# A change to a kernel

A Trainium2 kernel in raw Bass. Each change is traced through the code before it is run; then its result is given, and at the end why.

## The inputs

From the reference program:

~~~python
kernel_name = 'mk_early_fusion_d1_tok_img768_r4_ad33c6'
~~~

The reference program's inputs, by name, type and shape:

~~~text
x: float32 [4, 3, 64, 64]
txt: float32 [4, 128, 192]
L0_tok_W0: float32 [64, 48]
L0_tok_b0: float32 [64]
L0_tok_W1: float32 [64, 192]
L0_tok_b1: float32 [64]
L0_tok_W2: float32 [64, 768]
L0_tok_b2: float32 [64]
L0_tok_Wf: float32 [192, 192]
L0_tok_bf: float32 [192]
L0_tok_idx0: int32 [4096]
L0_tok_idx1: int32 [1024]
L0_tok_idx2: int32 [256]
L0_attn_in_proj_w: float32 [384, 192]
L0_attn_conv_w: float32 [192, 1, 4]
L0_attn_conv_b: float32 [192]
L0_attn_dt_w: float32 [192, 192]
L0_attn_dt_b: float32 [192]
L0_attn_B_w: float32 [16, 192]
L0_attn_C_w: float32 [16, 192]
L0_attn_A_log: float32 [192, 16]
L0_attn_D_param: float32 [192]
L0_attn_out_w: float32 [192, 192]
L0_attn_ln_g: float32 [192]
L0_attn_ln_b: float32 [192]
L0_ffn_Wr: float32 [8, 192]
L0_ffn_Wi: float32 [8, 768, 192]
L0_ffn_bi: float32 [8, 768]
L0_ffn_Wo: float32 [8, 192, 768]
L0_ffn_bo: float32 [8, 192]
~~~

## The kernel

This version passes the check below. Parts that the changes do not touch are left out, as marked.

~~~python
from contextlib import ExitStack
import concourse.bass as bass
import numpy as np
from concourse import mybir
F32 = mybir.dt.float32
BF16 = mybir.dt.bfloat16
I32 = mybir.dt.int32
U32 = mybir.dt.uint32
ALU = mybir.AluOpType
ACT = mybir.ActivationFunctionType
AX_X = mybir.AxisListType.X
P = 128
NB = 4
C = 192
CB = C - P
NJ = 3
L = NJ * P
NT = NJ * NB
EMB = 64
GROUP = 16
PATCH = [3, 12, 48]
N_IMG = 256
G0, G1, G2 = 32, 8, 2
S = 16
K = 4
U = 2 * L
E = 8
F = 768
FC = F // P
FH = F // 2
# ... lines 31 to 44 stand in the diff
C_NEG = C_ROW + 2 * S
C_E8 = C_NEG + 2
C_M12 = C_E8 + E
C_MASK = C_M12 + NT
C_IOTA = C_MASK + E * NT
# ... lines 50 to 56 stand in the diff
    c = np.zeros((P, N_CST), np.float32)
    c[:, C_ID:C_ID + P] = np.eye(P)
    c[:, C_UP:C_UP + P] = np.triu(np.ones((P, P)), 1)
    for pair in range(2):
        for part in range(3):
            for s in range(S):
                c[64 * pair + S * part + s, C_ROW + S * pair + s] = 1
        c[64 * pair + S:64 * pair + 3 * S, C_NEG] = -1
        c[64 * pair + 2 * S:64 * pair + 3 * S, C_NEG + 1] = -1
# ... lines 66 to 69 left out
    j, b = np.divmod(np.arange(NT), NB)
    for k in range(TOPK):
# ... lines 72 to 77 stand in the diff
    lo = np.floor(pos).astype(int)
    hi = np.minimum(lo + 1, n_in - 1)
    m = np.zeros((n_in, N_IMG), np.float32)
    m[lo, np.arange(N_IMG)] += 1 - (pos - lo)
    m[hi, np.arange(N_IMG)] += pos - lo
    out = np.zeros((copies, n_in, copies, N_IMG), np.float32)
# ... lines 84 to 86 left out
def build(nc, d, out):
    with ExitStack() as ctx:
        def sb(name, shape, dt=F32):
            return ctx.enter_context(nc.sbuf_tensor(name, shape, dt))
        def sem(name):
            return ctx.enter_context(nc.semaphore(name))
        cst = sb("cst", [P, N_CST])
        gidx = sb("gidx", [P, G0 + G1 + G2], I32)
        chan = sb("chan", [P, 2, N_CH])
        ln_gb = sb("ln_gb", [P, 2, C])
        b12 = sb("b12", [P, 1])
        b0 = sb("b0", [EMB, 1])
        ip_a = sb("ip_a", [P, 2 * C])
        ip_b = sb("ip_b", [CB, 2 * C])
        dw = sb("dw", [P, 2, C])
        bc = sb("bc", [P, 2, 2, 64])
        ow = sb("ow", [P, 2, C])
        wr = sb("wr", [P, 2, E])
        bo = sb("bo", [P, C])
        w_all = sb("w_all", [P, E * W_E])
# ... lines 107 to 109 left out
        u_cm = sb("u_cm", [P, 6 * L])
        z_cm = sb("z_cm", [P, 6 * L])
        dt_cm = sb("dt_cm", [P, 6 * L])
        dtu_cm = sb("dtu_cm", [P, 6 * L])
        y_cm = sb("y_cm", [P, W_E])
        decay = sb("decay", [P, 2, 2, L])
        drive = sb("drive", [P, 2, L])
        state = sb("state", [P, 2, L])
        hc = sb("hc", [P, 2, L])
        pick = sb("pick", [P, 3, S, P], BF16)
        b_parts = sb("b_parts", [P, 2, L], BF16)
        c_parts = sb("c_parts", [P, 2, L], BF16)
        a_neg = sb("a_neg", [P, 2, S])
# ... lines 123 to 131 left out
        first = sb("first", [P, E])
        tok_in = sb("tok_in", [P, MT], I32)
# ... lines 134 to 159 stand in the diff
        def halves(t):
            return t.rearrange("p (a c) -> p a c", a=2)
        drives = [drive[:, :, :], halves(w_all[:, scan_w:scan_w + U])]
# ... lines 163 to 168 stand in the diff
        def table(parts, *dims):
            nonlocal used
# ... lines 171 to 174 left out
            t = free[0][0:parts, used:used + size]
# ... lines 176 to 212 left out
        ps = ctx.enter_context(nc.psum_tensor("ps", [P, 8, 512], F32))
        def q3(t):
            return t.rearrange("p (q n) -> p q n", q=6)
        u3, z3, dt3, dtu3, y3 = (q3(t[:, 0:6 * L]) for t in (u_cm, z_cm, dt_cm, dtu_cm, y_cm))
        x3 = q3(x_cm[:, :])
        ident = cst[:, C_ID:C_ID + P]
        x_dram = nc.dram_tensor("x_dram", [NTOK, CW], F32, kind="Internal").ap()
        y_dram = nc.dram_tensor("y_dram", [TOPK * NTOK + P, C], F32, kind="Internal").ap()
# ... lines 221 to 226 stand in the diff
        gath0 = [sem("gath0_0"), sem("gath0_1")]
        dve_set = sem("dve_set")
        rearr = sem("rearr")
        pe_tok = sem("pe_tok")
        ev_tok = sem("ev_tok")
        h_ready = sem("h_ready")
        ln_step = sem("ln_step")
        std_rdy = sem("std_rdy")
        rstd_rdy = sem("rstd_rdy")
# ... lines 236 to 254 stand in the diff
        c_copied = sem("c_copied")
        driven = sem("driven")
# ... lines 257 to 289 left out
        y_sent = sem("y_sent")
# ... lines 291 to 304 stand in the diff
        def expert_loop(eng, step):
# ... lines 306 to 316 left out
        T_T1, T_T2, T_L12, T_UP = 1, 2, 3, 4
        V_T1, V_T2, V_L12, V_UP = 1, 3, 4, 6
# ... lines 319 to 326 left out
        def _(sp):
# ... lines 328 to 342 stand in the diff
                sp.dma_start(w_all[:, W_E * e:W_E * e + W_E], d["w_all"][:, W_E * e:W_E * e + W_E]).then_inc(ld_exp, 16)
            for j in range(NJ):
                sp.wait_ge(xf_rdy, j + 1)
                for c0, c1, src in ((0, C, 0), (C, CW, P)):
                    sp.dma_start(x_dram.rearrange("(b j p) c -> j p b c", b=NB, j=NJ)[j, :, :, c0:c1],
                                 xf[:, NB * j:NB * j + NB, src:C]).then_inc(x_sent, 16)
            sp.wait_ge(y_sent, 16 * MT)
# ... lines 350 to 353 left out
            for j in range(NJ):
                sp.wait_ge(summed_up, 2 * (j + 1))
                sp.dma_start(out.rearrange("b (j p) c -> j p b c", j=NJ)[j], h_tok[:, j, :, :]).then_inc(out_st, 16)
            sp.wait_ge(out_st, 16 * NJ)
        @block.gpsimd
        def _(pool):
# ... lines 360 to 369 left out
            pool.wait_ge(ld_mix, 16 * N_MIX)
            pool.wait_ge(xn_ready, NJ)
            for j in range(NJ):
                nc.gpsimd.tensor_tensor(h_tok[:, j, :, :], h_tok[:, j, :, :],
                                        ln_gb[:, 1:2, :].to_broadcast([P, NB, C]), ALU.add).then_inc(hb_rdy, 1)
            def state_output(n, s, p):
                at = s + S * n
                pool.wait_ge(scanned, s + (S * n + 3))
                pool.wait_ge(c_copied, s + (S * n + 1))
                if is_at_least(at, 2):
                    pool.wait_ge(summed, at - 1)
                nc.gpsimd.tensor_tensor(hcs[p], states[p], c_sb[p], ALU.mult).then_inc(hc_rdy, 1)
# ... lines 382 to 388 left out
            for k in range(TOPK):
# ... lines 390 to 392 left out
                nc.gpsimd.tensor_tensor(what[:, k, :, 1, :], at_hi[:, k, :, :],
                                        gate[:, k, :].rearrange("p (t o) -> p t o", o=1).to_broadcast([P, NT, MT]),
                                        ALU.mult).then_inc(whats, 1)
            pool.wait_ge(route, ROUTE_TOKENS)
            pool.wait_ge(x_sent, 16 * 2 * NJ)
# ... lines 398 to 402 left out
            for i in range(MT):
# ... lines 404 to 409 left out
                pool.indirect_dma_start(y_dram, bass.IndirectOffsetOnAxis(
# ... lines 411 to 442 stand in the diff
                for b in range(NB):
                    mm = nc.tensor.transpose(ps[0:48, 0, P * b:P * b + P],
# ... lines 445 to 455 stand in the diff
                                          start=False, stop=True)
                mm.then_inc(pe_tok, 1)
# ... lines 458 to 518 stand in the diff
                    pe.wait_ge(driven, at - 1)
                for i in range(2):
                    mm = nc.tensor.matmul(ps[:, 2 * p + i, 0:L],
                                          pick[:, US[n], bass.ds(s, 1), :].rearrange("p o c -> p (o c)"),
                                          b_parts[:, i, :], start=True, stop=True)
                mm.then_inc(b_wide, 1)
            def spread_c(n, s):
                at = s + S * n
                if is_at_least(at, 1):
                    pe.wait_ge(c_copied, at)
# ... lines 529 to 561 left out
            for j in range(NJ):
                for b in range(NB):
                    o = ps[:, 2 * j + b // 2, 256 * (b % 2):256 * (b % 2) + C]
                    hb = 64 * (b // 2)
# ... lines 566 to 658 left out
                down(i, p)
# ... lines 660 to 683 stand in the diff
                    r0[:, 192 * jt:192 * jt + 192].rearrange("p (b k c) -> p k b c", b=NB, k=GROUP),
                    g0[:, GROUP * jt:GROUP * jt + GROUP, :].rearrange("p k (b c) -> p k b c", b=NB),
                    ACT.Copy).then_inc(rearr, 1)
# ... lines 687 to 742 stand in the diff
                act.wait_ge(scanned, s + (S * n + 1))
                nc.scalar.activation(decay[:, p, :, 1:L], unit(dt3, US[n], 1, L - 1), ACT.Exp,
                                     scale=a_neg[:, g, bass.ds(s, 1)]).then_inc(decay_rdy, 1)
            def copy_c(n, s, p):
                at = s + S * n
                act.wait_ge(c_wide, s + (S * n + 1))
# ... lines 749 to 756 stand in the diff
                with act.Fori(1, S // 2) as m:
                    for p in range(2):
# ... lines 759 to 765 stand in the diff
                act.wait_ge(xft_ps, j + 1)
                if j == 2:
                    act.wait_ge(logit_ps, 1)
                nc.scalar.activation(xft_a[j % 2], ps[:, 6, :], ACT.Copy).then_inc(xft_rdy, 1)
                nc.scalar.activation(xft_b[j % 2], ps[0:CB, 7, :], ACT.Copy).then_inc(xft_rdy, 1)
            def logits(j):
                act.wait_ge(logit_ps, j + 1)
                nc.scalar.activation(logit[:, NB * j:NB * j + NB, :],
                                     ps[:, 2 * j, 0:NB * E].rearrange("p (t e) -> p t e", t=NB), ACT.Copy).then_inc(logit_rdy, 1)
# ... lines 775 to 785 left out
            nc.scalar.activation(gtmp[:, 0, :], gtmp[:, 0, :], ACT.Exp).then_inc(gate_e, 1)
            act.wait_ge(gt_ps, 1)
            nc.scalar.activation(gate_t, ps[:, 7, 0:NJ * P], ACT.Copy).then_inc(gt_rdy, 1)
# ... lines 789 to 799 left out
            def expert_tile(i, q):
# ... lines 801 to 806 left out
                nc.scalar.activation(y_out[:, p, :], ps[:, 6 + p, 0:C], ACT.Copy,
                                     scale=gate_s[:, bass.ds(i, 1)]).then_inc(y_rdy, 1)
            expert_loop(act, expert_tile)
        @block.vector
        def _(dve):
            v = nc.vector
            dve.wait_ge(ld_cst, 16)
# ... lines 814 to 822 left out
            v.memset(ycat_lo[EMB:EMB + 1, :], 1.0).then_inc(dve_set, 1)
            v.memset(x3[:, :, 0:K - 1], 0.0).then_inc(dve_set, 1)
# ... lines 825 to 836 left out
            def inverse(norm, j, n):
                dve.wait_ge(std_rdy, n + 1)
                t = slice(NB * j, NB * j + NB)
                v.reciprocal(rstd[:, norm, t], std[:, norm, t]).then_inc(rstd_rdy, 1)
# ... lines 841 to 847 stand in the diff
                    dve.wait_ge(ev_tok, V_UP + 3 * n)
                means(0, j, h_tok[:, j, :, :])
                inverse(0, j, n)
# ... lines 851 to 910 stand in the diff
                if is_at_least(at, 2):
                    dve.wait_ge(scanned, at + 1)
                v.tensor_tensor(drives[p], unit(dtu3, US[n]), bank2(2 * p), ALU.mult).then_inc(driven, 1)
            def scan_step(n, s, p):
                at = s + S * n
                dve.wait_ge(driven, s + (S * n + 1))
                dve.wait_ge(decay_rdy, s + (S * n + 1))
                if is_at_least(at, 2):
                    dve.wait_ge(hc_rdy, at - 1)
                v.tensor_tensor_scan(states[p].rearrange("p a c -> p (a c)"),
                                     decay[:, p, :, :].rearrange("p a c -> p (a c)"),
                                     drives[p].rearrange("p a c -> p (a c)"), 0.0,
                                     ALU.mult, ALU.add).then_inc(scanned, 1)
# ... lines 924 to 932 stand in the diff
                scan_step(n, s, p)
# ... lines 934 to 942 left out
            at = 0
            def step(ins):
# ... lines 945 to 947 left out
                dve.wait_ge(post, at)
# ... lines 949 to 982 left out
            dve.wait_ge(hb_rdy, NJ)
# ... lines 984 to 987 left out
            dve.wait_ge(post, at)
# ... lines 989 to 993 left out
            dve.wait_ge(post, at)
# ... lines 995 to 1000 left out
            dve.wait_ge(post, at)
# ... lines 1002 to 1079 left out
            def up_weights(i, p):
# ... lines 1081 to 1083 left out
                v.tensor_copy(w_now[p][:, 0:W_DN], w_all[:, bass.ds(e * W_E, W_DN)]).then_inc(up_rdy, 1)
# ... lines 1085 to 1112 left out
def kernel(**x):
# ... lines 1114 to 1125 left out
    def parts(w):
# ... lines 1127 to 1166 left out
~~~

## The check

Each version is built for the chip and then run in the instruction-level simulator with its race detector on. The run must end, and the outputs must be finite and agree with the reference within bounds. A version can fail by a data race, a semaphore race, a deadlock, NaN or inf, wrong values, a read of memory that it has not written, or a refusal by the build. The simulator fills memory that was never written with NaN and refuses most reads of bytes that still belong to an earlier tile. The race detector takes semaphore waits and drains, with what follows from them, as order. Queue order serves between TensorE's matmuls and transposes, except in the row-tile case below; on another engine it does not order a compute instruction's write after an earlier compute instruction's read, whatever the distance. It also counts as data races, when nothing orders them, two engines on one PSUM bank and 32-partition quadrant, reads included; two matmuls from different row tiles of one tiling mode into one bank and quadrant; and two Pool instructions in which different Q7 cores both read or both write the same 16 partitions, the cores being counted from each operand's start partition. A wait on an engine's compute instruction covers its earlier compute instructions. Most reads of SBUF or PSUM bytes last written under another tensor's name are refused, padding included.

## Change 1, to the kernel above

~~~diff
--- before.py
+++ after.py
@@ -31,14 +31,15 @@
 W_UA, W_UB, W_BI = 0, F, F + FH
 W_DN = W_BI + FC
 W_E = W_DN + FC * C + 2
+CHUNK = P + K - 1
 CW = C + CB
 TOPK = 2
 NTOK = NB * L
 NX = 4
 MT = (TOPK * NTOK + E * (P - 1)) // P
 EPS = 1e-5
-LOG1P = [0.9999999659255084, -0.4999944497632982, 0.33318121707353093, -0.2483539898720075, 0.19076880730853912,
-         -0.13602247612385465, 0.0775160866235987, -0.029074064606579537, 0.0051261021233726485]
+LOG1P_SCALE = 0.0051261021233726485
+LOG1P_PAIRS = [(-2.32946677, 0.4346165), (-0.08503787, 3.2738333), (-1.43055841, 2.7158022), (1.00917879, 1.1116931)]
 C_ID = 0
 C_UP = C_ID + P
 C_ROW = C_UP + P
@@ -50,7 +51,8 @@
 C_TOK = C_IOTA + P
 C_PAD = C_TOK + TOPK * NT
 C_EPS = C_PAD + 1
-N_CST = C_EPS + 1
+C_LOG = C_EPS + 1
+N_CST = C_LOG + len(LOG1P_PAIRS)
 H_W, H_CB, H_DTB, H_D, H_A = 0, 4, 5, 6, 7
 N_CH = H_A + S
 def constants():
@@ -72,6 +74,7 @@
         c[:, C_TOK + NT * k:C_TOK + NT * (k + 1)] = TOPK * (np.arange(P)[:, None] + L * b + P * j) + k + 1
     c[:, C_PAD] = TOPK * NTOK + np.arange(P) + 1
     c[:, C_EPS] = EPS
+    c[:, C_LOG:] = [a for a, _ in LOG1P_PAIRS]
     return c
 def interpolation(n_in, copies):
     pos = np.clip((np.arange(N_IMG) + 0.5) * (n_in / N_IMG) - 0.5, 0, n_in - 1)
@@ -134,26 +137,30 @@
         tok_out = sb("tok_out", [P, MT], I32)
         gate_s = sb("gate_s", [P, MT])
         texi = sb("texi", [1, MT], I32)
-        g0 = y_cm[:, 0:G0 * 12].rearrange("p (d r) -> p d r", d=G0)
-        g1 = y_cm[:, 384:768].rearrange("p (d r) -> p d r", d=G1)
-        g2 = y_cm[:, 768:1152].rearrange("p (d r) -> p d r", d=G2)
-        r0 = y_cm[:, 1152:1536]
-        r1 = y_cm[:, 1536:1920]
-        t0 = dt_cm[0:48, 0:1024]
-        t1 = dt_cm[0:96, 1024:1536]
-        t2 = dtu_cm[0:48, 0:1024]
-        y1 = dtu_cm[:, 1024:1152]
-        y2 = dtu_cm[0:64, 1152:1216]
-        i1 = u_cm[:, 0:512]
-        i2 = u_cm[0:64, 512:1536]
-        ycat_hi = decay[:, :, :, :].rearrange("p a b c -> p (a b c)")[:, 0:1024]
-        ycat_lo = dt_cm[0:EMB + 1, 1536:2048]
-        w2T = dtu_cm[0:PATCH[2], 1216:2240].rearrange("p (k e) -> p k e", k=GROUP)
-        hcf = hc[:, :, :].rearrange("p a c -> p (a c)")
-        w0T = hcf[0:PATCH[0] * GROUP, 0:EMB]
-        w1T = hcf[0:96, EMB:3 * EMB].rearrange("p (k e) -> p k e", k=2)
-        wf_hi = hcf[:, 192:384]
-        wf_lo = hcf[0:EMB + 1, 384:576]
+        taken = 0
+        def early(parts, n):
+            nonlocal taken
+            taken += n
+            return w_all[0:parts, taken - n:taken]
+        g0 = early(P, G0 * 12).rearrange("p (d r) -> p d r", d=G0)
+        g1 = early(P, G1 * 48).rearrange("p (d r) -> p d r", d=G1)
+        g2 = early(P, G2 * 192).rearrange("p (d r) -> p d r", d=G2)
+        r0 = early(P, 384)
+        r1 = early(P, 384)
+        t0 = early(48, 1024)
+        t1 = early(96, 512)
+        t2 = early(48, 1024)
+        y1 = early(P, 2 * EMB)
+        y2 = early(64, EMB)
+        i1 = early(P, 512)
+        i2 = early(64, 1024)
+        ycat_hi = early(P, NB * N_IMG)
+        ycat_lo = early(EMB + 1, NB * P)
+        w2T = early(PATCH[2], GROUP * EMB).rearrange("p (k e) -> p k e", k=GROUP)
+        w0T = early(PATCH[0] * GROUP, EMB)
+        w1T = early(96, 2 * EMB).rearrange("p (k e) -> p k e", k=2)
+        wf_hi = early(P, C)
+        wf_lo = early(EMB + 1, C)
         xt_a = drive[:, :, :].rearrange("p a c -> p (a c)")[:, 0:512]
         xt_b = state[:, :, :].rearrange("p a c -> p (a c)")[0:CB, 0:512]
         scan_w = (E - 1) * W_E
@@ -163,6 +170,8 @@
         states = [state[:, :, :], halves(w_all[:, scan_w + U:scan_w + 2 * U])]
         hcs = [hc[:, :, :], halves(w_all[:, scan_w + 2 * U:scan_w + 3 * U])]
         c_sb = [halves(x_cm[:, 0:U]), halves(x_cm[:, U:2 * U])]
+        squares = [w_all[:, scan_w + 6 * CHUNK * i:scan_w + 6 * CHUNK * (i + 1)] for i in range(2)]
+        rest = [w_all[:, scan_w + (12 + 2 * i) * CHUNK:scan_w + (14 + 2 * i) * CHUNK] for i in range(2)]
         free = [t[:, :, :, :].rearrange("p a b c -> p (a b c)") if t is decay else t[:, :, :].rearrange("p a c -> p (a c)")
                 for t in (decay, state, drive)]
         used = 0
@@ -221,6 +230,7 @@
         ld_idx = sem("ld_idx")
         ld_cst = sem("ld_cst")
         ld_tok = sem("ld_tok")
+        ld_in = sem("ld_in")
         ld_mix = sem("ld_mix")
         ld_exp = sem("ld_exp")
         gath12 = sem("gath12")
@@ -236,19 +246,24 @@
         xn_ready = sem("xn_ready")
         xt_ps = sem("xt_ps")
         xt_ready = sem("xt_ready")
-        xz_ps = sem("xz_ps")
-        xz_out = sem("xz_out")
-        conv_step = sem("conv_step")
         u_ready = sem("u_ready")
         z_ready = sem("z_ready")
         dt_ps = sem("dt_ps")
         bc_ps = sem("bc_ps")
-        bc_step = sem("bc_step")
-        sp_abs = sem("sp_abs")
-        sp_act = sem("sp_act")
-        sp_dve = sem("sp_dve")
+        a_exp = sem("a_exp")
+        x_ps = sem("x_ps")
+        z_ps = sem("z_ps")
+        x_out = sem("x_out")
+        conv_step = sem("conv_step")
+        split_step = sem("split_step")
+        linear_rdy = sem("linear_ready")
+        abs_rdy = sem("abs_ready")
+        exp_rdy = sem("exp_ready")
+        square_rdy = sem("square_ready")
         log_step = sem("log_step")
-        a_exp = sem("a_exp")
+        dt_rdy = sem("dt_ready")
+        dtu_rdy = sem("dtu_ready")
+        du_rdy = sem("du_ready")
         decay_rdy = sem("decay_rdy")
         b_wide = sem("b_wide")
         c_wide = sem("c_wide")
@@ -291,14 +306,27 @@
         y_back = [sem(f"y_back{j}") for j in range(NJ)]
         summed_up = sem("summed_up")
         out_st = sem("out_st")
-        N_TOK, N_MIX, N_EXP = 10, 8, 4
+        N_TOK, N_IN, N_MIX = 10, 2, 6
         JS = [2, 0, 1]
         US = [2, 0, 1]
+        RUNS = [(2 * P + K - 1, L), (0, P), (P, 2 * P + K - 1)]
         NORMS = [(1, 0), (1, 1), (2, 0), (1, 2), (2, 1), (2, 2)]
         def chan_group(u):
             return 1 if u == 2 else 0
         def unit(t, u, lo=0, n=L):
             return t[:, 2 * u:2 * u + 2, lo:lo + n]
+        def run_of(t3, n):
+            lo, hi = RUNS[n]
+            return (t3[:, 0:NB, lo:hi].rearrange("p (b k) n -> p b k n", b=2), t3[:, NB:6, lo:hi])
+        def dt_bank(n):
+            w = RUNS[n][1] - RUNS[n][0]
+            return (ps[:, 5:7, 0:2 * CHUNK].rearrange("p b (k n) -> p b k n", k=2)[:, :, :, 0:w],
+                    ps[:, 5:7, 2 * CHUNK:2 * CHUNK + w])
+        def bc_bank(w, n):
+            return ps[:, 1 + w, 0:2 * CHUNK].rearrange("p (i n) -> p i n", i=2)[:, :, 0:RUNS[n][1] - RUNS[n][0]]
+        def packed(t, n, a):
+            w = RUNS[n][1] - RUNS[n][0]
+            return t[:, 0:a * w].rearrange("p (a n) -> p a n", a=a)
         def bank2(b, n=L):
             return ps[:, b:b + 2, 0:n]
         block = ctx.enter_context(nc.Block())
@@ -328,15 +356,18 @@
             sp.dma_start(gidx[:, :], d["gidx"]).then_inc(ld_idx, 16)
             sp.dma_start(h_tok[:, 2, :, :], d["txt"].rearrange("b p c -> p b c")).then_inc(h_ready, 16)
             sp.dma_start(cst[:, :], d["cst"]).then_inc(ld_cst, 16)
+            for dst, name in ((ip_a[:, :], "ip_a"), (ip_b[:, :], "ip_b")):
+                sp.dma_start(dst, d[name]).then_inc(ld_in, 16)
             for dst, name in ((w0T, "w0T"), (w1T, "w1T"), (w2T, "w2T"), (b12[:, :], "b12"),
                               (b0[:, :], "b0"), (wf_hi, "wf_hi"), (wf_lo, "wf_lo"), (i1, "i1"), (i2, "i2"),
                               (chan[:, :, :], "chan")):
                 sp.dma_start(dst, d[name]).then_inc(ld_tok, 16)
-            for dst, name in ((ip_a[:, :], "ip_a"), (ip_b[:, :], "ip_b"), (dw[:, :, :], "dw"), (bc[:, :, :, :], "bc"),
-                              (ow[:, :, :], "ow"), (wr[:, :, :], "wr"), (bo[:, :], "bo")):
+            for dst, name in ((dw[:, :, :], "dw"), (bc[:, :, :, :], "bc")):
+                sp.dma_start(dst, d[name]).then_inc(ld_mix, 16)
+            for dst, name in ((ow[:, :, :], "ow"), (wr[:, :, :], "wr"), (bo[:, :], "bo")):
                 sp.dma_start(dst, d[name]).then_inc(ld_mix, 16)
             sp.dma_start(ln_gb[:, :, :], d["ln_gb"].to_broadcast([P, 2, C])).then_inc(ld_mix, 16)
-            sp.wait_ge(gath0[1], 16 * GROUP)
+            sp.wait_ge(ev_tok, V_UP + 6)
             for e in range(E):
                 if e == E - 1:
                     sp.wait_ge(y_step, 2 * 3)
@@ -411,32 +442,35 @@
                     ap=tok_out[:, i:i + 1].bitcast(U32), axis=0), y_out[:, i % 2, :], None).then_inc(y_sent, 16)
         @block.tensor
         def _(pe):
-            pe.wait_ge(ld_cst, 16)
-            pe.wait_ge(ld_tok, 16 * N_TOK)
-            pe.wait_ge(rearr, 1)
-            for b in range(NB):
-                mm = nc.tensor.transpose(ps[0:96, 0, P * b:P * b + P], r1[:, 96 * b:96 * b + 96], ident)
-            mm.then_inc(pe_tok, 1)
-            for n in range(G2):
-                for b in range(NB):
-                    mm = nc.tensor.transpose(ps[0:48, 1 + n, P * b:P * b + P], g2[:, n, 48 * b:48 * b + 48], ident)
-            mm.then_inc(pe_tok, 1)
-            pe.wait_ge(ev_tok, V_T2)
-            for half in range(2):
-                for kh in range(2):
-                    mm = nc.tensor.matmul(ps[:, 3, EMB * half:EMB * half + EMB], t1[:, 256 * kh + P * half:256 * kh + P * half + P],
-                                          w1T[:, kh, :], start=(kh == 0), stop=(kh == 1))
-            for k in range(GROUP):
-                mm = nc.tensor.matmul(ps[0:64, 4, 0:EMB], t2[:, 64 * k:64 * k + 64], w2T[:, k, :],
-                                      start=(k == 0), stop=(k == GROUP - 1))
-            mm.then_inc(pe_tok, 1)
-            pe.wait_ge(ev_tok, V_L12)
-            for b in range(NB):
-                o = ps[:, 5 + b // 2, N_IMG * (b % 2):N_IMG * (b % 2) + N_IMG]
-                nc.tensor.matmul(o[0:64, :], y1[:, EMB * (b // 2):EMB * (b // 2) + EMB],
-                                 i1[:, N_IMG * (b % 2):N_IMG * (b % 2) + N_IMG], start=True, stop=True)
-                mm = nc.tensor.matmul(o[64:128, :], y2, i2[:, N_IMG * b:N_IMG * b + N_IMG], start=True, stop=True)
-            mm.then_inc(pe_tok, 1)
+            def coarse_levels():
+                pe.wait_ge(ld_tok, 16 * N_TOK)
+                pe.wait_ge(rearr, 1)
+                for b in range(NB):
+                    mm = nc.tensor.transpose(ps[0:96, 0, P * b:P * b + P], r1[:, 96 * b:96 * b + 96], ident)
+                mm.then_inc(pe_tok, 1)
+                for n in range(G2):
+                    for b in range(NB):
+                        mm = nc.tensor.transpose(ps[0:48, 1 + n, P * b:P * b + P], g2[:, n, 48 * b:48 * b + 48], ident)
+                mm.then_inc(pe_tok, 1)
+                pe.wait_ge(ev_tok, V_T2)
+                pe.wait_ge(x_out, 2)
+                pe.wait_ge(z_ready, 2)
+                for half in range(2):
+                    for kh in range(2):
+                        nc.tensor.matmul(ps[:, 3, EMB * half:EMB * half + EMB],
+                                         t1[:, 256 * kh + P * half:256 * kh + P * half + P],
+                                         w1T[:, kh, :], start=(kh == 0), stop=(kh == 1))
+                for k in range(GROUP):
+                    mm = nc.tensor.matmul(ps[0:64, 4, 0:EMB], t2[:, 64 * k:64 * k + 64], w2T[:, k, :],
+                                          start=(k == 0), stop=(k == GROUP - 1))
+                mm.then_inc(pe_tok, 1)
+                pe.wait_ge(ev_tok, V_L12)
+                for b in range(NB):
+                    o = ps[:, 5 + b // 2, N_IMG * (b % 2):N_IMG * (b % 2) + N_IMG]
+                    nc.tensor.matmul(o[0:64, :], y1[:, EMB * (b // 2):EMB * (b // 2) + EMB],
+                                     i1[:, N_IMG * (b % 2):N_IMG * (b % 2) + N_IMG], start=True, stop=True)
+                    mm = nc.tensor.matmul(o[64:128, :], y2, i2[:, N_IMG * b:N_IMG * b + N_IMG], start=True, stop=True)
+                mm.then_inc(pe_tok, 1)
             def tokens_from_patches(jt):
                 base_v = 3 * jt
                 pe.wait_ge(rearr, 2 + jt)
@@ -445,11 +479,13 @@
                                              r0[:, 48 * (NB * jt + b):48 * (NB * jt + b) + 48], ident)
                 mm.then_inc(pe_tok, 1)
                 pe.wait_ge(ev_tok, V_UP + 1 + base_v)
-                nc.tensor.matmul(ps[0:EMB, 1, :], w0T, t0[:, 512 * jt:512 * jt + 512],
+                nc.tensor.matmul(ps[0:EMB, 0, :], w0T, t0[:, 512 * jt:512 * jt + 512],
                                  start=True, stop=True).then_inc(pe_tok, 1)
                 pe.wait_ge(ev_tok, V_UP + 2 + base_v)
-                for b in range(NB):
-                    o = ps[:, 2 + b // 2, 256 * (b % 2):256 * (b % 2) + C]
+                if jt == 0:
+                    pe.wait_ge(split_step, 10)
+                for b in range(NB):
+                    o = ps[:, 1 + b // 2, 256 * (b % 2):256 * (b % 2) + C]
                     c0 = N_IMG * b + P * jt
                     nc.tensor.matmul(o, ycat_hi[:, c0:c0 + P], wf_hi, start=True, stop=False)
                     mm = nc.tensor.matmul(o, ycat_lo[:, P * b:P * b + P], wf_lo,
@@ -458,61 +494,69 @@
             def in_projection(n):
                 pe.wait_ge(xn_ready, n + 1)
                 j = JS[n]
-                if n >= 1:
-                    pe.wait_ge(xt_ready, 2 * n)
+                if n:
+                    pe.wait_ge(z_ready, 2 * n)
                 for b in range(NB):
                     nc.tensor.transpose(ps[:, 7, P * b:P * b + P], xn[:, j, b, 0:P], ident)
-                mm = None
                 for b in range(NB):
                     mm = nc.tensor.transpose(ps[0:CB, 4, P * b:P * b + P], xn[:, j, b, P:C], ident)
                 mm.then_inc(xt_ps, 1)
                 pe.wait_ge(xt_ready, 2 * n + 2)
-                nc.tensor.matmul(ps[:, 5, :], ip_a[:, 0:P], xt_a, start=True, stop=False)
-                nc.tensor.matmul(ps[:, 5, :], ip_b[:, 0:P], xt_b, start=False, stop=True).then_inc(xz_ps, 1)
-                nc.tensor.matmul(ps[:, 6, :], ip_a[:, C:C + P], xt_a, start=True, stop=False)
-                nc.tensor.matmul(ps[:, 6, :], ip_b[:, C:C + P], xt_b, start=False, stop=True).then_inc(xz_ps, 1)
-                for half in range(2):
-                    for xz in range(2):
+                def others(xz):
+                    for half in range(2):
                         o = ps[64 * half:64 * half + 64, 4, 256 * xz:256 * xz + 256]
                         w = slice(C * xz + P, C * xz + C)
                         c = slice(256 * half, 256 * half + 256)
                         nc.tensor.matmul(o, ip_a[:, w], xt_a[:, c], start=True, stop=False)
                         mm = nc.tensor.matmul(o, ip_b[:, w], xt_b[:, c], start=False, stop=True)
-                mm.then_inc(xz_ps, 1)
+                    return mm
+                nc.tensor.matmul(ps[:, 3, :], ip_a[:, 0:P], xt_a, start=True, stop=False)
+                nc.tensor.matmul(ps[:, 3, :], ip_b[:, 0:P], xt_b, start=False, stop=True)
+                others(0).then_inc(x_ps, 1)
+                nc.tensor.matmul(ps[:, 7, :], ip_a[:, C:C + P], xt_a, start=True, stop=False)
+                nc.tensor.matmul(ps[:, 7, :], ip_b[:, C:C + P], xt_b, start=False, stop=True)
+                pe.wait_ge(x_out, 2 * n + 2)
+                others(1).then_inc(z_ps, 1)
+            def from_u(o, wa, wb, b, n):
+                hb = 64 * (b // 2)
+                t = slice(*RUNS[n])
+                nc.tensor.matmul(o, wa, u3[:, b, t], start=True, stop=False)
+                return nc.tensor.matmul(o, wb[hb:hb + 64], u3[hb:hb + 64, 4 + b % 2, t], start=False, stop=True)
+            def scan_inputs(n):
+                pe.wait_ge(u_ready, 2 * n + 2)
+                if n:
+                    pe.wait_ge(abs_rdy, 2 * n)
+                    pe.wait_ge(linear_rdy, 2 * n)
+                    pe.wait_ge(split_step, 10 * n)
+                w = RUNS[n][1] - RUNS[n][0]
+                for b in range(NB):
+                    from_u(ps[:, 5 + b // 2, CHUNK * (b % 2):CHUNK * (b % 2) + w], dw[:, 0, 0:P], dw[:, 1, 0:P], b, n)
+                for b in range(NB):
+                    mm = from_u(ps[64 * (b // 2):64 * (b // 2) + 64, 5 + b % 2, 2 * CHUNK:2 * CHUNK + w],
+                                dw[:, 0, P:C], dw[:, 1, P:C], b, n)
+                mm.then_inc(dt_ps, 1)
+                for m in range(2):
+                    for b in range(NB):
+                        mm = from_u(ps[64 * (b // 2):64 * (b // 2) + 64, 1 + m, CHUNK * (b % 2):CHUNK * (b % 2) + w],
+                                    bc[:, 0, m, :], bc[:, 1, m, :], b, n)
+                    mm.then_inc(bc_ps, 1)
+            pe.wait_ge(ld_cst, 16)
+            pe.wait_ge(ld_in, 16 * N_IN)
+            in_projection(0)
+            coarse_levels()
             pe.wait_ge(ld_mix, 16 * N_MIX)
             pe.wait_ge(ev_tok, V_UP)
-            in_projection(0)
+            scan_inputs(0)
             tokens_from_patches(0)
-            pe.wait_ge(xz_out, 4)
             in_projection(1)
             tokens_from_patches(1)
-            pe.wait_ge(xz_out, 8)
+            scan_inputs(1)
             in_projection(2)
-            pe.wait_ge(xz_out, 12)
-            def from_u(o, wa, wb, b, start_ok=True):
-                hb = 64 * (b // 2)
-                nc.tensor.matmul(o, wa, u3[:, b, :], start=True, stop=False)
-                return nc.tensor.matmul(o, wb[hb:hb + 64], u3[hb:hb + 64, 4 + b % 2, :], start=False, stop=True)
-            pe.wait_ge(u_ready, 3)
-            for w in range(2):
-                if w == 1:
-                    pe.wait_ge(bc_step, 2)
-                for b in range(NB):
-                    mm = from_u(ps[64 * (b // 2):64 * (b // 2) + 64, 6 + b % 2, 0:L], bc[:, 0, w, :], bc[:, 1, w, :], b)
-                mm.then_inc(bc_ps, 1)
-                if w == 0:
-                    for u in US:
-                        if u == 2:
-                            for b in range(NB):
-                                mm = from_u(ps[64 * (b // 2):64 * (b // 2) + 64, 4 + b % 2, 0:L],
-                                            dw[:, 0, P:C], dw[:, 1, P:C], b)
-                        else:
-                            for b in (2 * u, 2 * u + 1):
-                                mm = from_u(ps[:, b, 0:L], dw[:, 0, 0:P], dw[:, 1, 0:P], b)
-                        mm.then_inc(dt_ps, 1)
+            scan_inputs(2)
             pe.wait_ge(dve_set, 3)
-            pe.wait_ge(bc_step, 10)
-            pe.wait_ge(sp_dve, 9)
+            pe.wait_ge(split_step, 10 * 3)
+            pe.wait_ge(dtu_rdy, 3)
+            pe.wait_ge(abs_rdy, 2 * 3)
             def spread_b(n, s, p):
                 at = s + S * n
                 if is_at_least(at, 2):
@@ -660,24 +704,26 @@
             expert_loop(pe, expert_tile)
         @block.scalar
         def _(act):
-            act.wait_ge(gath12, 16 * (G2 + G1))
-            nc.scalar.activation(r1.rearrange("p (b d c) -> p d b c", b=NB, d=G1),
-                                 g1.rearrange("p d (b c) -> p d b c", b=NB), ACT.Copy).then_inc(rearr, 1)
-            act.wait_ge(pe_tok, T_T1)
-            nc.scalar.activation(t1.rearrange("p (k b t) -> p b k t", k=2, b=NB),
-                                 ps[0:96, 0, :].rearrange("p (b k t) -> p b k t", b=NB, k=2), ACT.Copy).then_inc(ev_tok, 1)
-            act.wait_ge(pe_tok, T_T2)
-            for n in range(G2):
-                nc.scalar.activation(t2[:, 512 * n:512 * n + 512].rearrange("p (k b t) -> p b k t", k=8, b=NB),
-                                     ps[0:48, 1 + n, :].rearrange("p (b k t) -> p b k t", b=NB, k=8), ACT.Copy).then_inc(ev_tok, 1)
-            act.wait_ge(pe_tok, T_L12)
-            nc.scalar.activation(y1, ps[:, 3, 0:2 * EMB], ACT.Copy)
-            nc.scalar.activation(y2, ps[0:64, 4, 0:EMB], ACT.Copy).then_inc(ev_tok, 1)
-            act.wait_ge(pe_tok, T_UP)
-            act.wait_ge(ld_tok, 16 * N_TOK)
-            for h in range(2):
-                nc.scalar.activation(ycat_hi[:, 512 * h:512 * h + 512], ps[:, 5 + h, :], ACT.Identity,
-                                     bias=b12[:, 0:1]).then_inc(ev_tok, 1)
+            def coarse_levels():
+                act.wait_ge(gath12, 16 * (G2 + G1))
+                nc.scalar.activation(r1.rearrange("p (b d c) -> p d b c", b=NB, d=G1),
+                                     g1.rearrange("p d (b c) -> p d b c", b=NB), ACT.Copy).then_inc(rearr, 1)
+                act.wait_ge(pe_tok, T_T1)
+                nc.scalar.activation(t1.rearrange("p (k b t) -> p b k t", k=2, b=NB),
+                                     ps[0:96, 0, :].rearrange("p (b k t) -> p b k t", b=NB, k=2), ACT.Copy).then_inc(ev_tok, 1)
+                act.wait_ge(pe_tok, T_T2)
+                for n in range(G2):
+                    nc.scalar.activation(t2[:, 512 * n:512 * n + 512].rearrange("p (k b t) -> p b k t", k=8, b=NB),
+                                         ps[0:48, 1 + n, :].rearrange("p (b k t) -> p b k t", b=NB, k=8), ACT.Copy)\
+                        .then_inc(ev_tok, 1)
+                act.wait_ge(pe_tok, T_L12)
+                nc.scalar.activation(y1, ps[:, 3, 0:2 * EMB], ACT.Copy)
+                nc.scalar.activation(y2, ps[0:64, 4, 0:EMB], ACT.Copy).then_inc(ev_tok, 1)
+                act.wait_ge(pe_tok, T_UP)
+                act.wait_ge(ld_tok, 16 * N_TOK)
+                for h in range(2):
+                    nc.scalar.activation(ycat_hi[:, 512 * h:512 * h + 512], ps[:, 5 + h, :], ACT.Identity,
+                                         bias=b12[:, 0:1]).then_inc(ev_tok, 1)
             def tokens_from_patches(jt):
                 act.wait_ge(gath0[jt], 16 * GROUP)
                 nc.scalar.activation(
@@ -687,56 +733,79 @@
                 act.wait_ge(pe_tok, T_UP + 1 + 3 * jt)
                 nc.scalar.activation(t0[:, 512 * jt:512 * jt + 512], ps[0:48, 0, :], ACT.Copy).then_inc(ev_tok, 1)
                 act.wait_ge(pe_tok, T_UP + 2 + 3 * jt)
-                nc.scalar.activation(ycat_lo[0:EMB, :], ps[0:EMB, 1, :], ACT.Identity,
+                nc.scalar.activation(ycat_lo[0:EMB, :], ps[0:EMB, 0, :], ACT.Identity,
                                      bias=b0[:, 0:1]).then_inc(ev_tok, 1)
                 act.wait_ge(pe_tok, T_UP + 3 + 3 * jt)
                 for h in range(2):
                     ins = nc.scalar.activation(h_tok[:, jt, 2 * h:2 * h + 2, :],
-                                               ps[:, 2 + h, :].rearrange("p (b c) -> p b c", b=2)[:, :, 0:C], ACT.Copy)
+                                               ps[:, 1 + h, :].rearrange("p (b c) -> p b c", b=2)[:, :, 0:C], ACT.Copy)
                 ins.then_inc(ev_tok, 1)
             def deviation(norm, j, n):
                 act.wait_ge(mean_rdy, n + 1)
                 t = slice(NB * j, NB * j + NB)
                 nc.scalar.activation(std[:, norm, t], mv[:, norm, t, 1], ACT.Sqrt, bias=cst[:, C_EPS:C_EPS + 1])\
                     .then_inc(std_rdy, 1)
-            def in_projection(n):
-                j = JS[n]
-                deviation(0, j, n)
+            def transposed(n):
+                deviation(0, JS[n], n)
                 act.wait_ge(xt_ps, n + 1)
                 nc.scalar.activation(xt_a, ps[:, 7, :], ACT.Copy).then_inc(xt_ready, 1)
                 nc.scalar.activation(xt_b, ps[0:CB, 4, :], ACT.Copy).then_inc(xt_ready, 1)
+            def x_and_gate(n):
+                j = JS[n]
                 t = slice(K - 1 + P * j, K - 1 + P * j + P)
-                act.wait_ge(xz_ps, 3 * n + 1)
-                nc.scalar.activation(x3[:, 0:NB, t], ps[:, 5, :].rearrange("p (b t) -> p b t", b=NB),
-                                     ACT.Copy).then_inc(xz_out, 1)
-                act.wait_ge(xz_ps, 3 * n + 2)
-                nc.scalar.activation(z3[:, 0:NB, P * j:P * j + P], ps[:, 6, :].rearrange("p (b t) -> p b t", b=NB),
-                                     ACT.Copy).then_inc(xz_out, 1)
-                act.wait_ge(xz_ps, 3 * n + 3)
+                act.wait_ge(x_ps, n + 1)
                 nc.scalar.activation(x3[:, NB:6, t], ps[:, 4, 0:256].rearrange("p (b t) -> p b t", b=2),
-                                     ACT.Copy).then_inc(xz_out, 1)
+                                     ACT.Copy).then_inc(x_out, 1)
+                nc.scalar.activation(x3[:, 0:NB, t], ps[:, 3, :].rearrange("p (b t) -> p b t", b=NB),
+                                     ACT.Copy).then_inc(x_out, 1)
+                act.wait_ge(z_ps, n + 1)
+                nc.scalar.activation(z3[:, 0:NB, P * j:P * j + P], ps[:, 7, :].rearrange("p (b t) -> p b t", b=NB),
+                                     ACT.Silu).then_inc(z_ready, 1)
                 nc.scalar.activation(z3[:, NB:6, P * j:P * j + P], ps[:, 4, 256:512].rearrange("p (b t) -> p b t", b=2),
-                                     ACT.Copy).then_inc(xz_out, 1)
-            in_projection(0)
+                                     ACT.Silu).then_inc(z_ready, 1)
+            def convolved(n):
+                for g in range(2):
+                    act.wait_ge(conv_step, 8 * n + K * (g + 1))
+                    nc.scalar.activation(run_of(u3, n)[g], run_of(y3, n)[g], ACT.Silu,
+                                         bias=chan[:, g, H_CB:H_CB + 1]).then_inc(u_ready, 1)
+            def exponentials(n):
+                act.wait_ge(dt_ps, n + 1)
+                for g in range(2):
+                    nc.scalar.activation(run_of(dt3, n)[g], dt_bank(n)[g], ACT.Abs,
+                                         bias=chan[:, g, H_DTB:H_DTB + 1]).then_inc(abs_rdy, 1)
+                act.wait_ge(abs_rdy, 2 * n + 2)
+                e = dt3[:, :, RUNS[n][0]:RUNS[n][1]]
+                nc.scalar.activation(e, e, ACT.Exp, scale=-1.0).then_inc(exp_rdy, 1)
+                act.wait_ge(exp_rdy, n + 1)
+                for i in range(len(LOG1P_PAIRS)):
+                    if n or i >= 2:
+                        act.wait_ge(log_step, 4 * n + i - 1 if i >= 2 else 4 * (n - 1) + 3 + i)
+                    nc.scalar.activation(packed(squares[i % 2], n, 6), e, ACT.Square,
+                                         bias=cst[:, C_LOG + i:C_LOG + i + 1]).then_inc(square_rdy, 1)
+            def skip_term(n):
+                act.wait_ge(dt_rdy, n + 1)
+                for g in range(2):
+                    nc.scalar.activation(run_of(y3, n)[g], run_of(u3, n)[g], ACT.Copy,
+                                         scale=chan[:, g, H_D:H_D + 1]).then_inc(du_rdy, 1)
+            act.wait_ge(ld_tok, 16 * N_TOK)
+            transposed(0)
+            x_and_gate(0)
+            coarse_levels()
+            convolved(0)
             tokens_from_patches(0)
-            in_projection(1)
+            transposed(1)
+            exponentials(0)
+            x_and_gate(1)
             tokens_from_patches(1)
-            in_projection(2)
-            act.wait_ge(xz_out, 12)
-            nc.scalar.activation(z_cm[:, :], z_cm[:, :], ACT.Silu).then_inc(z_ready, 1)
-            for n, u in enumerate(US):
-                act.wait_ge(conv_step, K * (n + 1))
-                g = chan_group(u)
-                nc.scalar.activation(unit(u3, u), unit(y3, u), ACT.Silu, bias=chan[:, g, H_CB:H_CB + 1]).then_inc(u_ready, 1)
-            act.wait_ge(bc_ps, 1)
+            skip_term(0)
+            convolved(1)
+            transposed(2)
+            exponentials(1)
             nc.scalar.activation(a_neg[:, :, :], chan[:, :, H_A:H_A + S], ACT.Exp).then_inc(a_exp, 1)
-            for n, u in enumerate(US):
-                g = chan_group(u)
-                act.wait_ge(dt_ps, n + 1)
-                nc.scalar.activation(unit(dt3, u), bank2(2 * u), ACT.Abs, bias=chan[:, g, H_DTB:H_DTB + 1]).then_inc(sp_act, 1)
-            for n, u in enumerate(US):
-                act.wait_ge(sp_act, 3 + n)
-                nc.scalar.activation(unit(dt3, u), unit(dt3, u), ACT.Exp, scale=-1.0).then_inc(sp_act, 1)
+            x_and_gate(2)
+            skip_term(1)
+            convolved(2)
+            exponentials(2)
             act.wait_ge(a_exp, 2)
             def decay_of(n, s, p):
                 g = chan_group(US[n])
@@ -749,8 +818,9 @@
                 if is_at_least(at, 2):
                     act.wait_ge(hc_rdy, at - 1)
                 nc.scalar.activation(c_sb[p], bank2(4), ACT.Copy).then_inc(c_copied, 1)
-            act.wait_ge(sp_dve, 3)
+            act.wait_ge(dt_rdy, 3)
             decay_of(0, 0, 0)
+            skip_term(2)
             for n in range(3):
                 decay_of(n, 1, 1)
                 copy_c(n, 0, 0)
@@ -759,7 +829,6 @@
                         decay_of(n, m * 2 + p, p)
                         copy_c(n, m * 2 + (p - 1), 1 - p)
                 if n < 2:
-                    act.wait_ge(sp_dve, 3 * n + 6)
                     decay_of(n + 1, 0, 0)
                 copy_c(n, S - 1, 1)
             def router_input(j):
@@ -841,7 +910,8 @@
                 dve.wait_ge(rstd_rdy, n + 1)
             def normalise(norm, dst, src, t):
                 return v.tensor_scalar(dst, src, mv[:, norm, t, 0:1], rstd[:, norm, t:t + 1], ALU.subtract, ALU.mult)
-            for n, j in enumerate(JS):
+            def input_norm(n):
+                j = JS[n]
                 if n == 0:
                     dve.wait_ge(h_ready, 16)
                 else:
@@ -851,60 +921,76 @@
                 for b in range(NB):
                     ins = normalise(0, xn[:, j, b, :], h_tok[:, j, b, :], NB * j + b)
                 ins.then_inc(xn_ready, 1)
-            dve.wait_ge(xz_out, 12)
+            def convolution(n):
+                dve.wait_ge(x_out, 2 * n + 2)
+                lo, hi = RUNS[n]
+                for g, q in ((0, slice(0, NB)), (1, slice(NB, 6))):
+                    at = 8 * n + K * g
+                    y = y3[:, q, lo:hi]
+                    v.tensor_scalar(y, x3[:, q, lo + K - 1:hi + K - 1], chan[:, g, H_W + K - 1:H_W + K], None,
+                                    ALU.mult).then_inc(conv_step, 1)
+                    for k in range(K - 1):
+                        dve.wait_ge(conv_step, at + k + 1)
+                        v.scalar_tensor_tensor(y, x3[:, q, lo + k:hi + k], chan[:, g, H_W + k:H_W + k + 1], y,
+                                               ALU.mult, ALU.add).then_inc(conv_step, 1)
+            def split(n):
+                lo, hi = RUNS[n]
+                part = [b_parts[:, :, lo:hi], c_parts[:, :, lo:hi]]
+                hi_lo = [packed(rest[w], n, 2) for w in range(2)]
+                for w in range(2):
+                    dve.wait_ge(bc_ps, 2 * n + w + 1)
+                    v.tensor_copy(part[w], bc_bank(w, n)).then_inc(split_step, 1)
+                for w in range(2):
+                    dve.wait_ge(split_step, 10 * n + w + 1)
+                    v.scalar_tensor_tensor(hi_lo[w], part[w], cst[:, C_NEG:C_NEG + 1], bc_bank(w, n), ALU.mult, ALU.add)\
+                        .then_inc(split_step, 1)
+                for w in range(2):
+                    dve.wait_ge(split_step, 10 * n + w + 3)
+                    v.tensor_copy(part[w], hi_lo[w]).then_inc(split_step, 1)
+                for w in range(2):
+                    dve.wait_ge(split_step, 10 * n + w + 5)
+                    v.scalar_tensor_tensor(hi_lo[w], part[w], cst[:, C_NEG + 1:C_NEG + 2], hi_lo[w], ALU.mult, ALU.add)\
+                        .then_inc(split_step, 1)
+                for w in range(2):
+                    dve.wait_ge(split_step, 10 * n + w + 7)
+                    v.tensor_copy(part[w], hi_lo[w]).then_inc(split_step, 1)
+            def softplus(n):
+                lo, hi = RUNS[n]
+                e, poly, dtu = dt3[:, :, lo:hi], y3[:, :, lo:hi], dtu3[:, :, lo:hi]
+                dve.wait_ge(abs_rdy, 2 * n + 2)
+                for g in range(2):
+                    v.tensor_scalar(run_of(dtu3, n)[g], dt_bank(n)[g], chan[:, g, H_DTB:H_DTB + 1], 0.0,
+                                    ALU.add, ALU.max).then_inc(linear_rdy, 1)
+                for i, (_, b) in enumerate(LOG1P_PAIRS):
+                    dve.wait_ge(square_rdy, 4 * n + i + 1)
+                    if i:
+                        dve.wait_ge(log_step, 4 * n + i)
+                    v.scalar_tensor_tensor(poly, packed(squares[i % 2], n, 6), b, e if i == 0 else poly,
+                                           ALU.add, ALU.mult).then_inc(log_step, 1)
+                dve.wait_ge(log_step, 4 * n + 4)
+                dve.wait_ge(linear_rdy, 2 * n + 2)
+                v.scalar_tensor_tensor(e, poly, LOG1P_SCALE, dtu, ALU.mult, ALU.add).then_inc(dt_rdy, 1)
+                dve.wait_ge(dt_rdy, n + 1)
+                v.tensor_tensor(dtu, e, u3[:, :, lo:hi], ALU.mult).then_inc(dtu_rdy, 1)
+            dve.wait_ge(ld_tok, 16 * N_TOK)
+            input_norm(0)
             dve.wait_ge(dve_set, 6)
-            for n, u in enumerate(US):
-                g = chan_group(u)
-                v.tensor_scalar(unit(y3, u), unit(x3, u, K - 1), chan[:, g, H_W + K - 1:H_W + K], None,
-                                ALU.mult).then_inc(conv_step, 1)
-                for k in range(K - 1):
-                    dve.wait_ge(conv_step, K * n + k + 1)
-                    v.scalar_tensor_tensor(unit(y3, u), unit(x3, u, k), chan[:, g, H_W + k:H_W + k + 1],
-                                           unit(y3, u), ALU.mult, ALU.add).then_inc(conv_step, 1)
-            hi = drive[:, :, :]
-            for w, parts in enumerate((b_parts, c_parts)):
-                n = 5 * w
-                dve.wait_ge(bc_ps, w + 1)
-                if w:
-                    dve.wait_ge(bc_step, 5)
-                v.tensor_copy(parts[:, :, :], bank2(6)).then_inc(bc_step, 1)
-                dve.wait_ge(bc_step, n + 1)
-                v.scalar_tensor_tensor(hi, parts[:, :, :], cst[:, C_NEG:C_NEG + 1], bank2(6), ALU.mult, ALU.add)\
-                    .then_inc(bc_step, 1)
-                dve.wait_ge(bc_step, n + 2)
-                v.tensor_copy(parts[:, :, :], hi).then_inc(bc_step, 1)
-                dve.wait_ge(bc_step, n + 3)
-                v.scalar_tensor_tensor(hi, parts[:, :, :], cst[:, C_NEG + 1:C_NEG + 2], hi, ALU.mult, ALU.add)\
-                    .then_inc(bc_step, 1)
-                dve.wait_ge(bc_step, n + 4)
-                v.tensor_copy(parts[:, :, :], hi).then_inc(bc_step, 1)
-                if w == 0:
-                    dve.wait_ge(a_exp, 1)
-                    v.tensor_scalar(a_neg[:, :, :], a_neg[:, :, :], -1.0, None, ALU.mult).then_inc(a_exp, 1)
-                    for m, u in enumerate(US):
-                        g = chan_group(u)
-                        dve.wait_ge(sp_act, m + 1)
-                        v.tensor_scalar(unit(dtu3, u), bank2(2 * u), chan[:, g, H_DTB:H_DTB + 1], 0.0,
-                                        ALU.add, ALU.max).then_inc(sp_abs, 1)
-            for n, u in enumerate(US):
-                dve.wait_ge(sp_act, 4 + n)
-                e, poly = unit(dt3, u), state[:, :, :]
-                v.tensor_scalar(poly, e, LOG1P[-1], None, ALU.mult).then_inc(log_step, 1)
-                for k, coefficient in enumerate(LOG1P[-2::-1]):
-                    dve.wait_ge(log_step, len(LOG1P) * n + k + 1)
-                    v.scalar_tensor_tensor(poly, poly, coefficient, e, ALU.add, ALU.mult).then_inc(log_step, 1)
-                dve.wait_ge(log_step, len(LOG1P) * (n + 1))
-                dve.wait_ge(sp_abs, n + 1)
-                v.tensor_tensor(unit(dt3, u), poly, unit(dtu3, u), ALU.add).then_inc(sp_dve, 1)
-                dve.wait_ge(sp_dve, 3 * n + 1)
-                v.tensor_tensor(unit(dtu3, u), unit(dt3, u), unit(u3, u), ALU.mult).then_inc(sp_dve, 1)
-                dve.wait_ge(sp_dve, 3 * n + 2)
-                g = chan_group(u)
-                v.tensor_scalar(unit(y3, u), unit(u3, u), chan[:, g, H_D:H_D + 1], None, ALU.mult).then_inc(sp_dve, 1)
+            convolution(0)
+            split(0)
+            input_norm(1)
+            softplus(0)
+            convolution(1)
+            input_norm(2)
+            split(1)
+            softplus(1)
+            dve.wait_ge(a_exp, 1)
+            v.tensor_scalar(a_neg[:, :, :], a_neg[:, :, :], -1.0, None, ALU.mult).then_inc(a_exp, 1)
+            convolution(2)
+            split(2)
+            softplus(2)
             for p in range(2):
                 v.memset(decay[:, p, :, 0:1], 0.0).then_inc(scanned, 1)
-            dve.wait_ge(bc_step, 10)
-            dve.wait_ge(sp_dve, 9)
+            dve.wait_ge(dtu_rdy, 3)
             def drive_step(n, s, p):
                 at = s + S * n
                 dve.wait_ge(b_wide, s + (S * n + 1))
@@ -924,9 +1010,10 @@
             def unit_output(n):
                 u = US[n]
                 dve.wait_ge(summed, S * (n + 1))
+                dve.wait_ge(du_rdy, 2 * NJ)
                 v.tensor_tensor(unit(y3, u), bank2(6), unit(y3, u), ALU.add).then_inc(y_step, 1)
                 dve.wait_ge(y_step, 2 * n + 1)
-                dve.wait_ge(z_ready, 1)
+                dve.wait_ge(z_ready, 2 * NJ)
                 v.tensor_tensor(unit(y3, u), unit(y3, u), unit(z3, u), ALU.mult).then_inc(y_step, 1)
             def state_pass(n, s, p):
                 drive_step(n, s, p)
~~~

### Trace

1. Hunks in order.
 - Constants: `CHUNK` = 131, `LOG1P_PAIRS`, `C_LOG`, and `cst` four columns wider.
 - Token-stage buffers move from `y_cm`, `dt_cm`, `dtu_cm`, `u_cm`, `decay` and `hc` into `w_all` through `early`.
 - `squares` and `rest` are added in `w_all` at `scan_w`.
 - Semaphores are renamed or added. `N_TOK` 10, `N_IN` 2, `N_MIX` 6, and `RUNS` with its view helpers.
 - SP: loads are split, and the expert loads wait `ev_tok`.
 - PE: new banks and order, with `scan_inputs` per run.
 - ACT and DVE: work is interleaved per run, with squared log1p factors, `split`, `softplus` and `skip_term`.
 - `unit_output` gains a `du_rdy` wait.

2. Do `early` and the scan scratch overlap? The widths are 5·384 = 1920, then 1024, 512, 1024, 128, 64, 512, 1024, 1024, 512, 1024, 64, 128, 192, 192, giving 9344. `W_E` = 1158 + 1152 + 2 = 2312, so `scan_w` = 16184. `squares` takes 12·131 = 1572 and `rest` ends at 16·131 = 2096, below 2312. The ranges are disjoint, and every byte is written and read under `w_all`.

3. May expert DMAs overwrite live early data? SP waits `V_UP + 6` = 12. `ev_tok` counts 1, 3, 4, 6, then three per `jt`, so 12 is the last `h_tok` evacuation. ACT issued it after `pe_tok`, hence after PE's reads of `ycat_*` and `wf_*`. The DVE memset of `ycat_lo` row 64 precedes `xn_ready`, which PE waited on. Expert 7 keeps its wait on `y_step` 6. Closed.

4. Load counts: ten tensors with `ld_tok`, two with `ld_in`, and `dw, bc, ow, wr, bo, ln_gb` = 6 with `ld_mix`. `chan` and the biases sit behind `ld_tok` on ACT and DVE. `cst` reaches ACT through `mean_rdy`.

5. Convolution ranges. Run 0 is 259..383 and reads `x3` columns 259..386, tokens 256..383 (j=2). Run 1 is 0..127 and reads 0..130, padding plus j=0. Run 2 is 128..258 and reads 128..261, tokens 125..258, all present after `x_out` 6. `x_and_gate(1)` writes 3..130 and `x_and_gate(2)` writes 131..258, neither read by the preceding convolution. `conv_step` runs 8n+4g+k+1, matching ACT's 8n+4 and 8n+8.

6. Banks of `in_projection`. Transposes go to 7 and 4, and ACT frees them at `xt_ready` 2n+2. x goes to bank 3 and bank 4 columns 0..255; z goes to bank 7 and, after `x_out` 2n+2, bank 4 columns 256..511. Does ACT read bank 4 while PE writes it? Its bank 4 read is the first `x_out` and PE waits for the second. The next transposes wait `z_ready` 2n. Coarse matmuls into 3 and 4 wait `x_out` 2 and `z_ready` 2. No collision is left.

7. Banks 1 and 2. Coarse transposes are evacuated by `ev_tok` 3. `scan_inputs(0)` writes B and C, and `tokens_from_patches(0)` waits `split_step` 10. `scan_inputs(1)` waits `u_ready` 4, which ACT raises after its `h_tok` reads of jt=1. `scan_inputs(2)` waits `split_step` 20. DVE reads bank 1 after `bc_ps` 2n+1 while PE may fill bank 2, a different bank.

8. Banks 5 and 6. The first write by `scan_inputs(0)` follows `ev_tok` 6. ACT reads them with Abs, and DVE reads them only after `abs_rdy` 2n+2, so the two readers do not meet. PE refills after `abs_rdy` and `linear_rdy` 2n.

9. Row tiles in banks 5 and 6. The first loop puts K=64, M=128 tiles at row 0 into bank 5 and row 64 into bank 6. The second puts K=64, M=64 tiles at row 64 into bank 5 partitions 64..127, and row 0 into bank 6 partitions 0..63. Do different row tiles race? The check names one tiling mode, and 64×128 differs from 64×64, with full-row matmuls between. The coarse `y2` tiles are 64×64, but the `ev_tok` wait separates them. In bank 1 or 2, row tile 0 writes partitions 0..63 and row tile 64 writes 64..127. Bank clearing is harmless because each group finishes before the next start; the Trainium skill's PSUM page says the start flag clears bits, not data. This stays the least certain spot, with the mode difference as its closing fact.

10. `split`: step values per n are 1,2 / 3,4 / 5,6 / 7,8 / 9,10, each waiting on its own predecessor two earlier. At n=1, `rest` is rewritten after `split_step` 11, which is past the old reads at 9 and 10. The Trainium skill's VectorE page warns that same-engine read-after-write needs a wait; each dependent pair has one.

11. Squares: for n=0, i=2 waits `log_step` 1 and i=3 waits 2. For n=1, i=0 waits 3 and i=1 waits 4, then 5 and 6. Each is exactly the last read of that buffer. DVE's final write to `e` follows `square_rdy` 4n+4, so ACT's reads are done.

12. Polynomial: at e=0 the factors 5.86103, 3.28107, 4.76230, 2.13013 multiply to 195.08; times 0.0051261 gives 1.0000. At e=1, 2.2021, 4.1110, 2.9012, 5.1485 give 135.22, times the scale 0.69315 = ln 2. Twice the sum of the offsets is -5.67177, matching the old coefficient ratio.

13. `y3` reuse: the convolution result is read by ACT's Silu, and `poly` follows a later ACT increment. `skip_term` writes after `dt_rdy` n+1. `unit_output` waits `du_rdy` 6 and `z_ready` 6, the exact totals. `u3` for ACT's own read is covered through DVE's chain.

14. Deadlock walk.
 - DVE norm0, conv0 and split0 need PE `scan_inputs(0)`, which needs ACT coarse and `convolved(0)`; none needs norm1.
 - ACT tokens0 needs split0, already reachable. Norm1 then opens `transposed(1)`, `exponentials(0)` pairs with `softplus(0)`, and `x_and_gate(1)` opens conv1.
 - Norm2 waits `ev_tok` 12 from tokens1. PE `scan_inputs(1)` needs `convolved(1)`, issued before `transposed(2)`.
 - `exponentials(1)` pairs with `softplus(1)`. `a_exp` 1 precedes DVE's conv2, and the last run follows alike. No cycle.

15. Scan entry: PE waits `split_step` 30, `dtu_rdy` 3 and `abs_rdy` 6, covering all readers of banks 0..7. DVE's own wait on `dtu_rdy` 3 covers its reads of `squares` and `rest` before `drives[1]` is written. ACT has `dt_rdy` 3 and `a_exp` 2. `xt_a` and `xt_b` are released through `b_wide`.

16. Forecast: nothing found fails. The riskiest new access is the mixed row-tile output in banks 5 and 6, closed by the different tile modes. Scratch reuse at `scan_w` is closed by `dtu_rdy` 3. A pass is expected.

Verdict before the run: it passes the check (chance of passing: 83 in 100).

### Result

The version passed the check.

## Why change 1 passed

A near version failed with a data race:

~~~text
PsumBankConflict: PSUM bank conflict (core 0): Activation READ(ps) and the earlier DVE READ(ps) both use PSUM bank 5, partitions 0-31, and nothing orders them: the earlier instruction is DVE instruction #81 and engine Activation is only synchronized with DVE instructions through #79.
[cut]
~~~

From that version to this one:

~~~diff
--- before.py
+++ after.py
@@ -936,8 +936,4 @@
             def split(n):
                 lo, hi = RUNS[n]
-                dve.wait_ge(dt_ps, n + 1)
-                for g in range(2):
-                    v.tensor_scalar(run_of(dtu3, n)[g], dt_bank(n)[g], chan[:, g, H_DTB:H_DTB + 1], 0.0,
-                                    ALU.add, ALU.max).then_inc(linear_rdy, 1)
                 part = [b_parts[:, :, lo:hi], c_parts[:, :, lo:hi]]
                 hi_lo = [packed(rest[w], n, 2) for w in range(2)]
@@ -962,4 +958,8 @@
                 lo, hi = RUNS[n]
                 e, poly, dtu = dt3[:, :, lo:hi], y3[:, :, lo:hi], dtu3[:, :, lo:hi]
+                dve.wait_ge(abs_rdy, 2 * n + 2)
+                for g in range(2):
+                    v.tensor_scalar(run_of(dtu3, n)[g], dt_bank(n)[g], chan[:, g, H_DTB:H_DTB + 1], 0.0,
+                                    ALU.add, ALU.max).then_inc(linear_rdy, 1)
                 for i, (_, b) in enumerate(LOG1P_PAIRS):
                     dve.wait_ge(square_rdy, 4 * n + i + 1)
~~~

The delicate place is banks 5 and 6, which two engines read. ACT's `ACT.Abs` and DVE's `ALU.add, ALU.max` both take `dt_bank(n)`. Both of its views cover banks 5 and 6, so disjoint columns do not help.

The deciding rule is the check's: two engines on one PSUM bank and 32-partition quadrant must be ordered, reads included. The Trainium skill's PSUM page says the same of the hardware and reports a ScalarE read against a VectorE read as a collision.

In this version `softplus` opens with `dve.wait_ge(abs_rdy, 2 * n + 2)`: 2, 4, 6 for the three runs. Both ACT reads of a run are then complete. In the other direction, PE refills only after `pe.wait_ge(linear_rdy, 2 * n)`, and ACT's next Abs waits `dt_ps`, so it follows DVE's reads.

The near version kept the DVE reads in `split`, behind only `dve.wait_ge(dt_ps, n + 1)`. ACT's Abs waits for the same `dt_ps` value, so one PE increment released both. The message reports an Activation read and the earlier DVE instruction #81 on bank 5, partitions 0-31, with Activation synchronized only through #79. The pair is likely the Abs and one of the moved `tensor_scalar` reads; the message does not name them.

The trace in hindsight. The forecast was right. Step 8 decided it: it placed the DVE reads after `abs_rdy` 2n+2 and PE's refill after both readers. Step 16 ranked the row tiles above this pair, yet step 8 had closed it.

Step 12 is false in one figure, "3.28107": 0.08503787² + 3.2738333 = 3.28106. Its product 195.08 stands. Step 14 is false in "DVE norm0, conv0 and split0 need PE `scan_inputs(0)`": only `split(0)` waits `bc_ps`. `convolution(0)` waits `x_out` 2, and `scan_inputs(0)` itself depends on it through `u_ready` 2.

Step 4's claim that `cst` reaches ACT through `mean_rdy` rests on left-out lines. For the checker, the pass settles step 9's doubt over row tiles in banks 5 and 6.

To carry over. When a PSUM result feeds both ScalarE and VectorE, check that one engine's read waits on the other's completion: a shared wait on the producing matmul orders neither reader, and two reads of one bank and quadrant still collide.
